# A change to a kernel

A Trainium2 kernel in raw Bass. Each change is traced through the code before it is run; then its result is given, and at the end why.

## The inputs

From the reference program:

~~~python
kernel_name = 'mk_perceiver_d1_seqx_r2_9a9650'
~~~

The reference program's inputs, by name, type and shape:

~~~text
x: float32 [16, 64, 512]
ctx_768: float32 [16, 1601, 384]
L0_xattn_ln1_g: float32 [512]
L0_xattn_ln1_b: float32 [512]
L0_xattn_ln2_g: float32 [384]
L0_xattn_ln2_b: float32 [384]
L0_xattn_Wq: float32 [512, 512]
L0_xattn_bq: float32 [512]
L0_xattn_Wk: float32 [384, 512]
L0_xattn_bk: float32 [512]
L0_xattn_Wv: float32 [384, 512]
L0_xattn_bv: float32 [512]
L0_xattn_Wo: float32 [512, 512]
L0_xattn_bo: float32 [512]
L0_attn_Wq: float32 [512, 512]
L0_attn_bq: float32 [512]
L0_attn_Wk: float32 [512, 512]
L0_attn_bk: float32 [512]
L0_attn_Wv: float32 [512, 512]
L0_attn_bv: float32 [512]
L0_attn_Wo: float32 [512, 512]
L0_attn_bo: float32 [512]
L0_attn_rel_emb: float32 [1023, 32]
L0_ffn_W1: float32 [2048, 512]
L0_ffn_b1: float32 [2048]
L0_ffn_W2: float32 [512, 2048]
L0_ffn_b2: float32 [512]
~~~

## The kernel

This version passes the check below. Parts that the changes do not touch are left out, as marked.

~~~python
from contextlib import ExitStack
import concourse.bass as bass
from concourse import mybir
F32 = mybir.dt.float32
F16 = mybir.dt.float16
BF16 = mybir.dt.bfloat16
ALU = mybir.AluOpType
ACT = mybir.ActivationFunctionType
AX = mybir.AxisListType
P = 128
def build_program(nc, A, out):
    B, L, D = A["x"].shape
    _, S, DC = A["ctx_768"].shape
    E = A["L0_xattn_Wq_turned"].shape[0]
    ROWS = B * L
    NT = ROWS // P
    KD, KC, KE = D // P, DC // P, E // P
    FT = S // P
    TAIL = S - FT * P
    NJ = FT + 1
    NP = B // 2
    CH = 4
# ... lines 23 to 28 stand in the diff
    WARM = 40
    LF = 2
    SMALL_AT = 6
# ... lines 32 to 34 left out
    with ctx:
        def sb(name, shape, dt=F32):
            return ctx.enter_context(nc.sbuf_tensor(name, shape, dt))
        def sem(name):
            return ctx.enter_context(nc.semaphore(name))
        bank = [ctx.enter_context(nc.psum_tensor(f"bank{i}", [P, 512], F32)) for i in range(2)]
        s_ps = ctx.enter_context(nc.psum_tensor("s_ps", [P, 2048], F32))
        scores_ps = [s_ps[:, 0:1024], s_ps[:, 1024:2048]]
        u_ps = ctx.enter_context(nc.psum_tensor("u_ps", [P, 512], F32))
        max_ps = ctx.enter_context(nc.psum_tensor("max_ps", [P, 512], F32))
        ones_f = sb("ones_f", [P, P])
        ident_f = sb("ident_f", [P, P])
# ... lines 47 to 50 left out
        for key, n in (("xattn_ln1_g", KD), ("xattn_ln1_b", KD), ("xattn_bq", KE), ("xattn_bk", KE),
                       ("xattn_ln2_g", KC), ("xattn_ln2_b", KC), ("xattn_bv", KE), ("attn_bq", KD),
                       ("attn_bk", KD), ("ffn_b1", A["L0_ffn_W1_turned"].shape[1] // P)):
# ... lines 54 to 70 left out
        area = sb("area", [P, AREA // 4])
        def carve(at, shape, dt=F32):
            size = 1
            for n in shape[1:]:
                size *= n
            size *= mybir.dt.size(dt)
            assert at % 4 == 0 and at + size <= AREA, (at, size)
            v = area[0:shape[0], at // 4:(at + size + 3) // 4]
            v = v if dt == F32 else v.bitcast(dt)
            if len(shape) > 2:
                letters = "abcde"[:len(shape) - 1]
                v = v.rearrange(f"p ({' '.join(letters)}) -> p {' '.join(letters)}", **{l: n for l, n in zip(letters[1:], shape[2:])})
            return v, at + (size + 3) // 4 * 4
        at = 0
        xwo, at = carve(at, [P, KE, D])
        wvT, at = carve(at, [P, KE, DC])
        wqT, at = carve(at, [P, KE, D])
        wkT, at = carve(at, [P, KE, DC + 1])
        wqk, at = carve(at, [P, KD, DC + 1])
# ... lines 90 to 92 left out
        products, _ = carve(free, [P, D])
        xwvo, at = carve(at, [P, KC, D])
# ... lines 95 to 98 left out
        abv, _ = carve(at, [P, D])
        xvo_bias, at = carve(at, [P, D])
        F = A["L0_ffn_W1_turned"].shape[1]
        KF = F // P
        H = D // A["L0_attn_rel_emb_turned"].shape[0]
        DH = D // H
        HC = P // DH
        HP = H // 2
        REL = 2 * L
        MAXP = (A["L0_attn_rel_emb_turned"].shape[1] + 1) // 2
        rows16, at = carve(at, [P, 5, H])
        relT, at = carve(at, [P, REL])
        xbo, at = carve(at, [P, D])
        abo, at = carve(at, [P, D])
        fb2, at = carve(at, [P, D])
        small, at = carve(at, [P, 80])
        DENSE_BIG = at
        WPIECE = 4 * F // 4
        wsum_raw, _ = carve(0, [P, 4, WPIECE])
        def pair(shape, dt=F32):
            nonlocal at
            v0, at = carve(at, shape, dt)
            v1, at = carve(at, shape, dt)
            return [v0, v1]
        a_sb, at = carve(at, [P, KC, ROWS])
        raw = pair([P, 2, NJ, DC])
        y, free = carve(at - 2 * NJ * DC * 4, [P, NT, D])
        padded, free = carve(free, [P, KE, 32])
# ... lines 127 to 133 stand in the diff
        mv = pair([P, NS, 2])
        ve = pair([P, NS])
        rs = pair([P, NS])
        negmu = pair([P, NS])
        mx, at = carve(at, [P, NCH])
        mone, at = carve(at, [P, 1])
        mq, at = carve(at, [P, 1])
        ebias, at = carve(at, [P, 1])
# ... lines 142 to 147 stand in the diff
        awq, at = carve(at, [P, KD, D])
        awk, at = carve(at, [P, KD, D])
        awv, at = carve(at, [P, KD, D])
        awo, at = carve(at, [P, KD, D])
        cnat, at = carve(at, [P, DC])
        assert at <= DENSE_KEPT
        at = DENSE_BIG
        w1T, at = carve(at, [P, KD, F], F16)
        w2T, at = carve(at, [P, KF, D], F16)
        wraw = pair([P, WPIECE])
        ln2_mv, at = carve(at, [P, NT, 2])
        ln2_r, at = carve(at, [P, NT])
        yn, at = carve(at, [P, D])
        yT, at = carve(at, [P, KD, P])
        q2T, at = carve(at, [P, KD, P])
        k2T, at = carve(at, [P, KD, P])
        v2, at = carve(at, [P, 2, D // 2])
        gs, at = carve(at, [P, H, REL])
        rsk, at = carve(at, [P, H, L])
        ssb, at = carve(at, [P, H, L])
        psb, at = carve(at, [P, H, L])
        ptT, at = carve(at, [P, HP, P])
        ctxT, at = carve(at, [P, KD, P])
        zn, at = carve(at, [P, D])
        zh, at = carve(at, [P, KD, P], F16)
        zl, at = carve(at, [P, KD, P], F16)
        xb2, at = carve(at, [P, D])
        xc, at = carve(at, [P, D])
        wraw += [carve(at + i * WPIECE * 4, [P, WPIECE])[0] for i in range(2)]
        gf, at = carve(at, [P, KF, P])
        gh, at = carve(at, [P, KF, P], F16)
        gl, at = carve(at, [P, KF, P], F16)
        ot, _ = carve(at, [P, D])
        wneg, at = carve(at, [P, WPIECE], F16)
# ... lines 182 to 186 left out
        skew = nc.dram_tensor("skew", (P, H * REL), F32, kind="Internal").ap()
        ws, wr, ww = bank[0], bank[1], max_ps
        hbank = [s_ps[:, 512 * i:512 * (i + 1)] for i in range(HC)]
        gbank = [scores_ps[1][:, 0:512], scores_ps[1][:, 512:1024]]
        names = []
# ... lines 192 to 204 stand in the diff
                    "y_ready y_turned yT_taken").split()
        names += ("q_ps q_taken k_ps k_taken v_ps v_taken relative_ps relative_taken skew_stored skew_loaded").split()
        names += ("att_scores_ps clip_done radd_done rowmax_done rowsub_done rowexp_done rowsum_done row_scale_step "
                    "probs_ready probs_turned probs_taken values_ps values_taken att_out_ps att_out_taken ln2_stats "
                    "ln2_moments ln2_var ln2_rstd z_ready residual2_ready").split()
        names += ("z_turned z_high_ready z_low_ready hidden_ps gelu_done gelu_high_ready gelu_low_ready0 "
# ... lines 211 to 216 stand in the diff
        ctx_in = A["ctx_768"]
        tb = [s_ps[:, 512 * i:512 * (i + 1)] for i in range(4)]
        xb3 = [bank[0], bank[1], max_ps]
# ... lines 220 to 226 stand in the diff
        FBANK = [wr, ww, wr, ww]
        W_BUF = [0, 1, 2, 3, 0, 1, 0, 1]
        W_AFTER = {4: 0, 5: 1, 6: 4, 7: 5}
        NW = 8
# ... lines 231 to 234 left out
        def at_least(eng, semaphore, value):
            if not (isinstance(value, int) and value <= 0):
                eng.wait_ge(semaphore, value)
        def stat_at(u, j):
            return 4 * (j // 2) + 2 * u + j % 2 if j < FT else 2 * FT + u
        POOL_NORMS = 3 * (NB - 1) + 2
        def tiles_of(b):
# ... lines 242 to 248 stand in the diff
        out_rows = out.rearrange("b l d -> (b l) d")
        def rows(t):
            return slice(t * P, (t + 1) * P) if isinstance(t, int) else bass.ds(t * P, P)
# ... lines 252 to 258 left out
        def _(sp):
            sp.dma_start(wkT[:, :, 0:DC], A["L0_xattn_Wk_turned"].rearrange("(c p) d -> p c d", p=P)).then_inc(s["wkT_loaded"], 16)
            sp.dma_start(wqT[:, :, :], A["L0_xattn_Wq_turned"].rearrange("(c p) d -> p c d", p=P)).then_inc(s["wqT_loaded"], 16)
            sp.dma_start(vec[:, :], A["columns"]).then_inc(s["vec_loaded"], 16)
            sp.dma_start(ln2_b, A["L0_xattn_ln2_b"].partition_broadcast(P)).then_inc(s["rows_b_loaded"], 16)
            sp.dma_start(ln1_b, A["L0_xattn_ln1_b"].partition_broadcast(P)).then_inc(s["rows_b_loaded"], 16)
            for t in range(NT):
                sp.dma_start(x_sb[:, t, :], A["x"].rearrange("b l d -> (b l) d")[t * P:(t + 1) * P, :]).then_inc(x_loaded[t // (NT // 2)], 16)
            def load_pair(p, k):
                b = p % 2
                for u in range(2):
                    if 2 * k < FT:
                        full = ctx_in[2 * p + u, 0:FT * P, :].rearrange("(p j) d -> p j d", j=FT)
                        sp.dma_start(raw[b][:, u, 2 * k:2 * k + 2, :], full[:, 2 * k:2 * k + 2, :]).then_inc(raw_loaded[b][k], 16)
                    else:
                        sp.dma_start(raw[b][0:TAIL, u, FT, :], ctx_in[2 * p + u, FT * P:S, :]).then_inc(raw_loaded[b][k], 16)
# ... lines 275 to 288 stand in the diff
                src = w_piece(i)
                sp.dma_start(wsum_raw[:, i % 4, :].rearrange("p (c e) -> p c e", c=src.shape[1]), src).then_inc(wsum_loaded[i % 4], 16)
            sp.wait_ge(s["a_ready"], 2 * KC)
            sp.wait_ge(s["xvo_ps"], XVO_ROW + 1)
            for i in range(4):
                load_for_sum(i)
# ... lines 295 to 307 stand in the diff
            def load_w(i):
                if i in W_AFTER:
                    sp.wait_ge(s["ternary_done"], W_AFTER[i] + 1)
                src = w_piece(i)
                sp.dma_start(wraw[W_BUF[i]].rearrange("p (c e) -> p c e", c=src.shape[1]), src).then_inc(wraw_loaded[W_BUF[i]], 16)
            sp.wait_ge(s["tile_weighted"], NJ * (NP - 1))
            load_w(0)
            load_w(1)
            sp.wait_ge(s["chunk_scored"], NCH * NP)
# ... lines 317 to 322 stand in the diff
                             half.partition_broadcast(L)).then_inc(s["abv_loaded"], 16)
            load_w(4)
            load_w(5)
            def skew_store(t):
                at_least(sp, s["radd_done"], t)
                sp.wait_ge(s["relative_taken"], HC * (t + 1))
                sp.dma_start(skew, gs.rearrange("p h r -> p (h r)")).then_inc(s["skew_stored"], 16)
            def skew_load(t):
                sp.wait_ge(s["skew_stored"], 16 * (t + 1))
                for v in range(2):
                    src = bass.AP(tensor=skew.tensor, offset=v * L * H * REL + L - 1, ap=[[H * REL - 1, L], [REL, H], [1, L]])
                    sp.dma_start(rsk[v * L:(v + 1) * L, :, :], src).then_inc(s["skew_loaded"], 16)
            def store(t):
                wait_alone(sp, s["out_ready"], t + 1)
                sp.dma_start(out_rows[rows(t), :], ot).then_inc(s["stored"], 16)
# ... lines 338 to 347 left out
            sp.wait_ge(s["stored"], 16 * NT)
        @block.gpsimd
        def _(pool):
            pool.memset(ones_f[:, :], 1.0).then_inc(s["consts_ready"], 1)
# ... lines 352 to 356 left out
            for i in range(2):
                sl = slice(NT // 2 * i, NT // 2 * (i + 1))
                pool.wait_ge(s["ln_var"], i + 1)
                pool.tensor_tensor(ln_r[:, sl], ln_ve[:, sl], minus_half[:, 0:NT // 2], ALU.pow).then_inc(s["ln_rstd"], 1)
            def rstd(p, g):
                b, n = p % 2, 4 if g < NB - 1 else 2
                sl = slice(4 * g, 4 * g + n)
                pool.wait_ge(s["var_ready"], NB * p + g + 1)
                pool.tensor_tensor(rs[b][:, sl], ve[b][:, sl], minus_half[:, 0:n], ALU.pow).then_inc(s["rstd_ready"], 1)
                pool.wait_ge(s["negmu_ready"], NB * p + g + 1)
                pool.wait_ge(s["rstd_ready"], NB * p + g + 1)
            def norm(p, j, u):
                b, i, m = p % 2, stat_at(u, j), P if j < FT else TAIL
                pool.tensor_scalar(raw[b][0:m, u, j, :], raw[b][0:m, u, j, :], negmu[b][0:m, i:i + 1], rs[b][0:m, i:i + 1],
# ... lines 371 to 377 stand in the diff
                    pool.wait_ge(s["x_biased"], 1)
                    for t in (2 * (p - 3), 2 * (p - 3) + 1):
                        pool.tensor_tensor(x_sb[:, t, :], x_sb[:, t, :], xbo, ALU.add).then_inc(s["x_biased"], 1)
            for p in range(NP):
# ... lines 382 to 393 left out
            def dense(t, proj, att, ffn):
                if proj:
                    pw(VE1, RS1, t, "ln1_var", "ln1_rstd")
                if att:
                    pool.wait_ge(s["ln2_var"], t)
# ... lines 399 to 404 stand in the diff
        @block.scalar
        def _(act):
            act.wait_ge(s["vec_loaded"], 16)
            for c in range(KD):
                act.wait_ge(s["query_weights_ps"], c + 1)
                act.activation(wqk[:, c, :], tb[c][:, 0:DC + 1], ACT.Identity, bias=0.0, scale=col("xattn_ln1_g", c)).then_inc(s["query_weights_out"], 1)
            def rows_out(h):
                for t in range(NT // 2 * h, NT // 2 * (h + 1)):
                    act.wait_ge(s["xT_ready"], t + 1)
                    act.copy(yT_all[:, :, t * P:(t + 1) * P], xb3[t % 3][:, :].rearrange("p (c r) -> p c r", c=KD)).then_inc(s["yT_out"], 1)
            def xvo_out(i, src):
                act.wait_ge(s["xvo_ps"], i + 1)
                if i < XVO_ROW:
                    if i == 0:
                        act.wait_ge(s["sv_ready"], 1)
                    act.activation(xwvo[:, i, :], src[:, :], ACT.Identity, bias=0.0, scale=col("xattn_ln2_g", i)).then_inc(s["xvo_taken"], 1)
                else:
                    act.copy(xvo_bias, src[:, :]).then_inc(s["xvo_taken"], 1)
            act.wait_ge(s["part_rows_ps"], 1)
            act.copy(part_rows[:, 0:DC + 1], u_ps[:, 0:DC + 1]).then_inc(s["part_rows_out"], 1)
            rows_out(0)
            act.wait_ge(s["query_weights_ps"], KD + 2)
            act.copy(u_const[:, :], u_ps[:, 8:8 + KC]).then_inc(s["query_weights_out"], 1)
            act.copy(c_const[:, :], u_ps[:, 16:17]).then_inc(s["query_weights_out"], 1)
            rows_out(1)
            def magnitude(i, half):
                if half == 0:
                    act.wait_ge(wsum_loaded[i % 4], 16 * (i // 4 + 1))
# ... lines 433 to 447 stand in the diff
                           (s_ps[:, CH * P:FT * P], slice(CH * P, FT * P)))[part]
                act.activation(pb[:, sl], src, ACT.Exp, bias=ebias[:, :], scale=1.0,
                               accum_out=zs[:, part:part + 1]).then_inc(s["exp_done"], 1)
            def pt_out(q, g):
                n = min(CH, NJ - CH * g)
# ... lines 453 to 457 left out
                act.copy(pT[0:m, o:o + n, :], max_ps[0:m, 0:n * P].rearrange("p (s k) -> p s k", k=P)).then_inc(s["pt_taken"], 1)
            def context_out(r):
                act.wait_ge(s["pt_turned"], PT_COUNT[r, NCH] + 1)
                act.copy(cT[:, :, r * P:(r + 1) * P], max_ps[:, 0:KC * P].rearrange("p (c q) -> p c q", c=KC)).then_inc(s["pt_taken"], 1)
            for p in range(NP + 2):
                q, r = p - 1, p - 2
# ... lines 464 to 470 stand in the diff
                            if j == 1:
                                exps(q, 0)
# ... lines 473 to 478 stand in the diff
                        context_out(r)
                    if 2 <= p < 6 and 2 <= b < 6:
# ... lines 481 to 492 left out
            def pt_out(t):
                for i in range(2):
                    act.wait_ge(s["probs_turned"], 2 * t + i + 1)
                    at_least(act, s["values_ps"], t)
                    act.copy(ptT[:, 4 * i:4 * i + 4, :].rearrange("p a b -> p (a b)"), gbank[i]).then_inc(s["probs_taken"], 1)
            def yT_out(t):
                act.wait_ge(s["y_turned"], t + 1)
                at_least(act, s["v_ps"], t)
                act.copy(yT.rearrange("p a b -> p (a b)"), ws[:, :]).then_inc(s["yT_taken"], 1)
# ... lines 502 to 539 left out
        def _(pe):
# ... lines 541 to 557 left out
            def query_constants():
# ... lines 559 to 562 left out
                pe.matmul(u_ps[:, 16:17], part_rows[:, DC:DC + 1].to_broadcast([P, P]), ones_f[:, 0:1], start=True,
                          stop=True).then_inc(s["query_weights_ps"], 1)
            def const_row():
                pe.wait_ge(s["query_weights_out"], KD)
                for c in range(KD):
                    ins = pe.matmul(tb[3][:, c * P:(c + 1) * P], wqk[:, c, DC:DC + 1].to_broadcast([P, P]), ident_f[:, :], start=True, stop=True)
                ins.then_inc(s["crow_ps"], 1)
            def fold(h, m, dst):
                if m == 0:
                    pe.wait_ge(s["yT_out"], NT // 2 * (h + 1))
                    pe.wait_ge(s["query_weights_out"], OUT_C)
                for c in range(KD):
                    ins = pe.matmul(dst[:, :], wqk[:, c, m * P:(m + 1) * P], yT_all[:, c, h * 512:(h + 1) * 512], start=(c == 0), stop=(c == KD - 1))
                ins.then_inc(s["folded_ps"], 1)
            def xvo(i, dst):
# ... lines 578 to 581 left out
                else:
                    for e in range(KE):
                        ins = pe.matmul(dst[:, :], sv_vec[:, e:e + 1].to_broadcast([P, P]), xwo[:, e, :], start=(e == 0), stop=(e == KE - 1))
                ins.then_inc(s["xvo_ps"], 1)
            def extra(j):
                kind, i = EXTRA[j]
                dst = (u_ps, max_ps)[j % 2]
                if kind == "fold":
# ... lines 590 to 598 stand in the diff
            pe.wait_ge(s["query_bias_ready"], 1)
            for e in range(KE):
                ins = pe.matmul(u_ps[32 * e:32 * (e + 1), 0:DC + 1], padded[:, e, :], wkT[:, e, :], start=True, stop=True)
# ... lines 602 to 608 left out
            fold(0, 2, tb[2])
            def turn(p, j):
                b, m, g = p % 2, P if j < FT else TAIL, j // 2
# ... lines 612 to 640 stand in the diff
                                        x[:, u, c, 0:n], start=(c == 0), stop=(c == KC - 1))
                ins.then_inc(s["chunk_scored"], 1)
            def turn_probs(q, g):
                n = min(CH, NJ - CH * g)
                m = P if n == CH else TAIL
                at_least(pe, s["pt_taken"], PT_COUNT[q, g])
                if (q, g) == (SMALL_AT - 1, 2):
                    pe.wait_ge(s["small_step"], 4)
                if q == 0 and g == 0:
                    pe.wait_ge(s["xvo_taken"], WO_OUT + XVO_ROW)
# ... lines 651 to 654 left out
            def weighted(q, j):
# ... lines 656 to 658 left out
                if j % CH == 0:
                    pe.wait_ge(s["pt_taken"], PT_COUNT[q, j // CH] + 1)
# ... lines 661 to 664 left out
            def small_sums(q):
                pe.wait_ge(s["pt_taken"], PT_COUNT[q, 1] + 1)
                pe.wait_ge(s["wsum_done"], 2 * NW)
                pe.matmul(max_ps[:, REL:REL + 2 * NW], ones_f[:, :], sm(WSUM, 2 * NW), start=True, stop=True).then_inc(s["small_ps"], 1)
                pe.wait_ge(s["b1_step"], 1)
                pe.transpose(max_ps[0:1, 2 * P:3 * P], sm(BMAX), ident_f[:, :]).then_inc(s["small_ps"], 1)
            def spread_b1():
                pe.wait_ge(s["b1_step"], 2)
                pe.matmul(max_ps[:, 3 * P:3 * P + 2], ones_f[0:1, :], small[0:1, 44:46], start=True, stop=True).then_inc(s["small_ps"], 1)
            def turn_context(r):
                pe.wait_ge(s["pt_taken"], PT_COUNT[r, NCH])
                pe.wait_ge(s["context_scaled"], r + 1)
                for c in range(KC):
                    ins = pe.transpose(max_ps[:, c * P:(c + 1) * P], cnat[:, c * P:(c + 1) * P], ident_f[:, :])
                ins.then_inc(s["pt_turned"], 1)
            for p in range(NP + 2):
                q, r = p - 1, p - 2
# ... lines 682 to 690 stand in the diff
                        turn_probs(q, (3, 5, 6).index(b) + 1)
                    if p == SMALL_AT and b == 4:
                        small_sums(q)
# ... lines 694 to 708 left out
            pe.wait_ge(s["dense_loaded"], 16 * 4)
# ... lines 710 to 773 left out
            def q_or_k(t, dst, w, done, ffn):
                pe.wait_ge(s["yT_taken"], t + 1)
                if ffn:
                    pe.wait_ge(s["gelu_done"], KF * (t - LF) + (12 if w is awq else 16))
# ... lines 778 to 783 left out
                for c in range(KD):
                    ins = pe.matmul(ws[:, :], ctxT[:, c, :], awo[:, c, :], start=(c == 0), stop=(c == KD - 1))
                ins.then_inc(s["att_out_ps"], 1)
# ... lines 787 to 793 stand in the diff
                    for h in range(HC):
                        ins = pe.matmul(hbank[h][:, c * REL:(c + 1) * REL], q2T[h * DH:(h + 1) * DH, c, :], relT[h * DH:(h + 1) * DH, :],
                                        start=True, stop=True)
# ... lines 797 to 853 left out
        def _(dve):
# ... lines 855 to 895 left out
            def row_stats(h):
# ... lines 897 to 904 left out
                dve.tensor_scalar(ln_ve[:, half[0]:half[-1] + 1], ln_mv[:, half[0]:half[-1] + 1, 1], 1.0 + EPS, EPS * EPS, ALU.mult,
                                  ALU.add).then_inc(s["ln_var"], 1)
            def row_norm(h):
                dve.wait_ge(s["ln_rstd"], h + 1)
                for t in range(NT // 2 * h, NT // 2 * (h + 1)):
                    dve.tensor_scalar(y[:, t, :], x_sb[:, t, :], ln_mv[:, t, 0:1], ln_r[:, t:t + 1], ALU.subtract,
                                      ALU.mult).then_inc(s["ln_done"], 1)
# ... lines 912 to 917 left out
            def weights(h, c, src):
                dve.wait_ge(s["folded_ps"], KC * h + c + 1)
                dve.tensor_scalar(a_sb[:, c, h * 512:(h + 1) * 512], src[:, :], u_const[:, c:c + 1], cols("xattn_ln2_g", c), ALU.add,
                                  ALU.mult).then_inc(s["a_ready"], 1)
            def query_constants():
                dve.wait_ge(s["crow_ps"], 1)
                dve.wait_ge(s["ln_done"], NT)
                for t in range(NT):
                    at_least(dve, s["cq_sums"], t)
                    dve.tensor_tensor_reduce(yw, y[:, t, :], tb[3][:, :], 1.0, 0.0, ALU.mult, ALU.add, cq[:, t:t + 1]).then_inc(s["cq_sums"], 1)
# ... lines 928 to 933 stand in the diff
            dve.wait_ge(s["xvo_loaded"], 32)
            row_sum(2, wvT, ln2_b)
            dve.tensor_tensor(sv_vec[:, :], row_sums[:, 2, :], vector("xattn_bv"), ALU.add).then_inc(s["sv_ready"], 1)
            def own_norm(p, g):
                b, i = p % 2, stat_at(1, 2 * g + 1)
                dve.wait_ge(s["negmu_ready"], NB * p + g + 1)
                dve.wait_ge(s["rstd_ready"], NB * p + g + 1)
                dve.tensor_scalar(raw[b][:, 1, 2 * g + 1, :], raw[b][:, 1, 2 * g + 1, :], negmu[b][:, i:i + 1], rs[b][:, i:i + 1], ALU.add,
# ... lines 942 to 948 stand in the diff
                dve.wait_ge(s["cq_ready"], 1)
                dve.wait_ge(s["pair_max"], p + 1)
                dve.tensor_scalar(mq[:, :], mone[:, :], cq[:, p:p + 1], None, ALU.add).then_inc(s["max_shifted"], 1)
                dve.wait_ge(s["max_shifted"], p + 1)
                dve.tensor_scalar(ebias[:, :], mq[:, :], cq[:, p:p + 1], -1.0, ALU.subtract, ALU.mult).then_inc(s["exp_bias_ready"], 1)
            def reciprocal(q):
                dve.wait_ge(s["exp_done"], 3 * (q + 1))
                dve.tensor_reduce(zt[:, :], zs[:, :], AX.X, ALU.add).then_inc(s["sums_added"], 1)
                dve.wait_ge(s["sums_added"], q + 1)
                dve.reciprocal(rz[:, q % 2:q % 2 + 1], zt[:, :]).then_inc(s["reciprocal_ready"], 1)
            def context(r):
                dve.wait_ge(s["tile_weighted"], NJ * (r + 1))
                dve.wait_ge(s["reciprocal_ready"], r + 1)
                at_least(dve, s["pt_turned"], PT_COUNT[r - 1, NCH] + 1 if r >= 1 else 0)
                dve.tensor_scalar(cnat, u_ps[:, 0:DC], rz[:, r % 2:r % 2 + 1], None, ALU.mult).then_inc(s["context_scaled"], 1)
# ... lines 964 to 968 left out
            def small_values():
                dve.wait_ge(s["small_ps"], 2)
                for w in range(2):
                    link(dve.tensor_reduce(sm(WSCALE + w), max_ps[:, REL + NW * w:REL + NW * (w + 1)], AX.X, ALU.add))
                dve.tensor_reduce(small[0:1, 44:45], max_ps[0:1, 2 * P:3 * P], AX.X, ALU.max).then_inc(s["b1_max_step"], 1)
                dve.tensor_reduce(small[0:1, 45:46], max_ps[0:1, 2 * P:3 * P], AX.X, ALU.max).then_inc(s["b1_max_step"], 1)
# ... lines 975 to 987 left out
            dve.tensor_reduce(sm(BMAX), vec[:, VEC["ffn_b1"][0]:VEC["ffn_b1"][0] + KF], AX.X, ALU.max, apply_absolute_value=True).then_inc(s["b1_step"], 1)
            def ternary(i):
# ... lines 990 to 994 left out
                dst = w1T[:, i, :] if i < NW // 2 else w2T[:, 4 * i - 16:4 * i - 12, :].rearrange("p c e -> p (c e)")
# ... lines 996 to 998 left out
            for p in range(NP + 2):
                q, r = p - 1, p - 2
                for b in range(NB):
# ... lines 1002 to 1005 left out
                    if p < NP and b in (3, 5):
                        chunk_max(p, (b - 3) // 2)
                    if p == SMALL_AT and b == 5:
                        scale_of_hidden()
                    first = NJ * p + LEAD + sum(STATS_AT[:b])
                    for w in range(first, min(first + STATS_AT[b], NJ * NP)):
                        stats(w)
# ... lines 1013 to 1018 stand in the diff
                        context(r)
                    if 0 <= q < NP and b == 2:
                        reciprocal(q)
                    if p == NP and b >= NB - 2:
                        ternary(b - NB + 2)
                    pn, g = (p, b + 1) if b < NB - 1 else (p + 1, 0)
# ... lines 1025 to 1027 left out
            def layer_norm(t, src, dst, stat, mvc, vec_, rsc, names):
                a, b, c_, d_, e_ = names
                dve.bn_stats(sm(stat, 6), src).then_inc(s[a], 1)
# ... lines 1031 to 1033 left out
                dve.tensor_scalar(sm(vec_), sm(mvc + 1), EPS, None, ALU.add).then_inc(s[c_], 1)
                dve.wait_ge(s[d_], t + 1)
                dve.tensor_scalar(dst, src, sm(mvc), sm(rsc), ALU.subtract, ALU.mult).then_inc(s[e_], 1)
            def softmax_a(t):
                dve.wait_ge(s["att_scores_ps"], t + 1)
                at_least(dve, s["rowexp_done"], t)
                dve.tensor_scalar(ssb.rearrange("p (h c) b -> p h (c b)", h=HC), s_ps[:, :].rearrange("p (h n) -> p h n", h=HC)[:, :, 0:KD * L], 1e5, -1e5, ALU.min, ALU.max).then_inc(s["clip_done"], 1)
                dve.wait_ge(s["clip_done"], t + 1)
                dve.wait_ge(s["skew_loaded"], 32 * (t + 1))
                dve.tensor_tensor(ssb, ssb, rsk, ALU.add).then_inc(s["radd_done"], 1)
# ... lines 1044 to 1107 left out
            def dense(t, proj, att, ffn):
# ... lines 1109 to 1126 left out
                if t == 0:
                    dve.wait_ge(s["abv_loaded"], 32)
# ... lines 1129 to 1140 left out
def kernel(**inputs):
# ... lines 1142 to 1147 left out
    given = {name: _np.asarray(a) for name, a in inputs.items()}
    laid = {name: given[name] for name in ("x", "ctx_768", "L0_xattn_ln1_b", "L0_xattn_ln2_b", "L0_xattn_Wo", "L0_xattn_bo",
                                           "L0_attn_Wq", "L0_attn_Wk", "L0_attn_Wv", "L0_attn_Wo", "L0_attn_bv", "L0_attn_bo", "L0_ffn_b2")}
# ... lines 1151 to 1156 stand in the diff
    nc = _bacc.Bacc("TRN2", target_bir_lowering=False, num_devices=1)
    arrays, args = {}, {}
    for name, a in laid.items():
        a = _np.ascontiguousarray(a)
        arrays[f"in_{name}_dram"] = a
        args[name] = nc.dram_tensor(f"in_{name}_dram", a.shape, _mybir.dt.from_np(a.dtype), kind="ExternalInput").ap()
# ... lines 1163 to 1165 left out
~~~

## The check

Each version is built for the chip and then run in the instruction-level simulator with its race detector on. The run must end, and the outputs must be finite and agree with the reference within bounds. A version can fail by a data race, a semaphore race, a deadlock, NaN or inf, wrong values, a read of memory that it has not written, or a refusal by the build. The simulator fills memory that was never written with NaN and refuses most reads of bytes that still belong to an earlier tile.

## Change 1, to the kernel above

~~~diff
--- before.py
+++ after.py
@@ -23,6 +23,8 @@
     NCH = (NJ + CH - 1) // CH
     NL = (NJ + 1) // 2
     LEAD = 6
+    GIVEN = (1, 2)
+    TURNED = [j for j in range(NJ) if j // CH not in GIVEN]
     STATS_AT = [0, 2, 2, 2, 2, 2, 3]
     NB = (NJ + 1) // 2
     NK = FT * P + TAIL
@@ -127,7 +129,7 @@
         part_rows, free = carve(free, [P, 512])
         assert free <= at
         xT = pair([P, 2, KC, CH * P])
-        yw, _ = carve(at - 2 * KC * CH * P * 4, [P, D])
+        yw = fb2
         pb, at = carve(at, [P, NK])
         NS = 2 * NJ
         st = pair([P, NS, 6])
@@ -142,6 +144,8 @@
         zs, at = carve(at, [P, 3])
         zt, at = carve(at, [P, 1])
         rz, at = carve(at, [P, 2])
+        xT_tail, at = carve(at, [P, 2, KC, TAIL])
+        factors = fb2
         pT = yT_all[:, KC, :].rearrange("p (s k) -> p s k", k=P)
         NSLOT = ROWS // P
         at = 0
@@ -192,13 +196,13 @@
         names += ("consts_ready ident_ready padding_set vec_loaded vec_ready rows_b_loaded wqT_loaded wkT_loaded "
                     "xvo_loaded").split()
         names += ("ln_stat ln_aggr ln_var ln_rstd ln_done xT_ready yT_out").split()
-        names += ("query_weights_ps query_weights_out crow_ps cq_products cq_sums cq_ready folded_ps a_ready xvo_ps "
+        names += ("query_weights_ps query_weights_out mean_ps a_centred crow_ps cq_products cq_sums cq_ready folded_ps a_ready xvo_ps "
                     "xvo_taken padding_zeroed row_summed key_bias_ready query_bias_ready sv_ready part_rows_ps part_rows_out").split()
         names += ("key_stats_done key_moments_done negmu_ready var_ready rstd_ready key_normed key_normed_v key_turned "
-                    "turned_copied").split()
+                    "turned_copied factors_ps factors_copied").split()
         names += ("chunk_scored chunk_max pair_max max_shifted exp_bias_ready exp_done sums_added reciprocal_ready "
                     "pt_turned pt_taken tile_weighted context_scaled").split()
-        names += ("dense_loaded rows_loaded abv_loaded zeros_done small_ps b1_step b1_max_step "
+        names += ("dense_loaded fb2_loaded rows_loaded abv_loaded zeros_done small_ps b1_step b1_max_step "
                     "small_step wsum_done wthr_ready neg_done ternary_done "
                     "x_biased").split()
         names += ("xattn_ps xattn_taken residual_ready ln1_stats ln1_moments ln1_var ln1_rstd "
@@ -211,6 +215,7 @@
                     "gelu_low_ready1 ffn_out_ps out_ready stored").split()
         s = {n: sem(n) for n in names}
         raw_loaded = [[sem(f"raw_loaded{b}{k}") for k in range(NL)] for b in range(2)]
+        given_loaded = [sem(f"given_loaded{c}") for c in GIVEN]
         x_loaded = [sem(f"x_loaded{h}") for h in range(2)]
         wsum_loaded = [sem(f"wsum_loaded{i}") for i in range(4)]
         wraw_loaded = [sem(f"wraw_loaded{i}") for i in range(4)]
@@ -220,7 +225,8 @@
         OUT_C = KD + 2
         XVO_ROW, WO_OUT = KC, 1
         EXTRA = {j: ("fold", j) for j in range(KC)}
-        EXTRA |= {KC + i: ("xvo", i) for i in range(XVO_ROW + 1)}
+        EXTRA |= {KC + h: ("mean", h) for h in range(2)}
+        EXTRA |= {KC + 2 + i: ("xvo", i) for i in range(XVO_ROW + 1)}
         PT_USES = [(k, q, g) for k in range(NP + 2) for q, g in ((k - 1, 0), (k - 2, NCH), (k - 1, 1), (k - 1, 2), (k - 1, 3))
                    if 0 <= q < NP]
         PT_COUNT = {(q, g): i for i, (k, q, g) in enumerate(PT_USES)}
@@ -242,7 +248,10 @@
             return range(2 * b, min(2 * b + 2, NJ))
         def score_of(ch):
             return s_ps[:, ch * CH * P:(ch + 1) * CH * P] if ch < NCH - 1 else max_ps[:, 0:TAIL]
-        tbank = [bank[0], bank[1], s_ps[:, 1536:2048]]
+        tbank = [bank[0], bank[1]]
+        factors_bank = s_ps[:, 1536:2048]
+        def slot(ch):
+            return xT_tail if ch == NCH - 1 else xT[ch % 2]
         def wait_alone(eng, semaphore, value):
             eng.wait_ge(s["ident_ready"], 1)
             eng.wait_ge(semaphore, value)
@@ -275,14 +284,25 @@
             def load_next(p, k):
                 sp.wait_ge(s["tile_weighted"], NJ * (p - 2) + min(2 * k + 2, NJ))
                 load_pair(p, k)
+            def load_given(p, ch):
+                at_least(sp, s["chunk_scored"], NCH * (p - 1) + 2 if ch == 1 else NCH * p + 1)
+                i = GIVEN.index(ch)
+                for u in range(2):
+                    sp.dma_start(xT[ch % 2][:, u, :, :], A["ctx_turned"][2 * p + u].rearrange("(c d) k -> d c k", d=P)[:, :, i * CH * P:(i + 1) * CH * P]
+                                 ).then_inc(given_loaded[i], 16)
             for k in range(NL):
                 load_pair(0, k)
+            load_given(0, 1)
             sp.dma_start(wvT, A["L0_xattn_Wv_turned"].rearrange("(c p) d -> p c d", p=P)).then_inc(s["xvo_loaded"], 16)
             sp.dma_start(xwo, A["L0_xattn_Wo"].rearrange("(c p) e -> p c e", p=P)).then_inc(s["xvo_loaded"], 16)
             sp.wait_ge(s["xT_ready"], NT)
             sp.wait_ge(s["cq_sums"], NT)
-            for k in range(NL):
+            for k in range(3):
                 load_pair(1, k)
+            load_given(0, 2)
+            for k in range(3, NL):
+                load_pair(1, k)
+            load_given(1, 1)
             def load_for_sum(i):
                 if i >= 4:
                     sp.wait_ge(s["wsum_done"], 2 * (i - 3))
@@ -295,13 +315,17 @@
             first_rel = MAXP - L
             for h in range(HC):
                 sp.dma_start(relT[h * DH:(h + 1) * DH, :], A["L0_attn_rel_emb_turned"][:, first_rel:first_rel + REL]).then_inc(s["rows_loaded"], 16)
-            for dst, key in ((xbo, "xattn_bo"), (abo, "attn_bo"), (fb2, "ffn_b2")):
+            for dst, key in ((xbo, "xattn_bo"), (abo, "attn_bo")):
                 sp.dma_start(dst, A["L0_" + key].partition_broadcast(P)).then_inc(s["rows_loaded"], 16)
+            load_given(1, 2)
             for p in range(2, NP):
                 for k in range(NL):
                     load_next(p, k)
+                    if k == 2:
+                        load_given(p, 1)
                     if p in (4, 5) and k in (2, 5):
                         load_for_sum(2 * p - 4 + (k - 2) // 3)
+                load_given(p, 2)
             sp.wait_ge(s["wsum_done"], 2 * NW)
             for dst, key in ((awq, "attn_Wq"), (awk, "attn_Wk"), (awv, "attn_Wv"), (awo, "attn_Wo")):
                 sp.dma_start(dst, A["L0_" + key].rearrange("(c p) e -> p c e", p=P)).then_inc(s["dense_loaded"], 16)
@@ -317,6 +341,8 @@
             load_w(2)
             load_w(3)
             sp.wait_ge(s["x_biased"], 1)
+            sp.wait_ge(s["chunk_max"], NCH * NP)
+            sp.dma_start(fb2, A["L0_ffn_b2"].partition_broadcast(P)).then_inc(s["fb2_loaded"], 16)
             for o in range(2):
                 half = A["L0_attn_bv"].rearrange("(c o n) -> o c n", o=2, n=P)[o]
                 sp.dma_start(abv[o * L:(o + 1) * L, 0:D // 2].rearrange("p (c n) -> p c n", n=P),
@@ -371,7 +397,7 @@
                                    ALU.add, ALU.mult).then_inc(s["key_normed"], 1)
             def with_bias(p):
                 if p == 2:
-                    pool.wait_ge(s["rows_loaded"], 16 * (HC + 3))
+                    pool.wait_ge(s["rows_loaded"], 16 * (HC + 2))
                     pool.wait_ge(s["xvo_taken"], WO_OUT + XVO_ROW)
                     pool.tensor_tensor(xbo, xbo, xvo_bias, ALU.add).then_inc(s["x_biased"], 1)
                 else:
@@ -399,6 +425,8 @@
                     pool.tensor_tensor(ln2_r[:, t - 1:t], sm(VE2), minus_half[:, 0:1], ALU.pow).then_inc(s["ln2_rstd"], 1)
                 if ffn:
                     pool.wait_ge(s["att_out_taken"], t - LF + 1)
+                    if t == LF:
+                        pool.wait_ge(s["fb2_loaded"], 16)
                     at_least(pool, s["out_ready"], t - LF)
                     pool.tensor_tensor(xb2, tile(t - LF), fb2, ALU.add).then_inc(s["residual2_ready"], 1)
             run_dense(pool, dense)
@@ -433,15 +461,20 @@
                 part = wsum_raw[:, i % 4, half * WPIECE // 2:(half + 1) * WPIECE // 2]
                 act.activation(part, part, ACT.Abs, bias=0.0, scale=1.0, accum_out=sm(WSUM + 2 * i + half)).then_inc(s["wsum_done"], 1)
             def evacuate(p, j):
-                c, m = NCH * p + j // CH, P if j < FT else TAIL
-                if c == 1:
+                m = P if j < FT else TAIL
+                if p == 0 and j == TURNED[1]:
                     act.wait_ge(s["cq_sums"], NT)
-                at_least(act, s["chunk_scored"], c - 1)
+                at_least(act, s["chunk_scored"], NCH * (p - 1) + 3 if j < FT else NCH * p)
                 for u in range(2):
-                    i = 2 * (NJ * p + j) + u
+                    i = 2 * (len(TURNED) * p + TURNED.index(j)) + u
                     act.wait_ge(s["key_turned"], i + 1)
-                    act.copy(xT[c % 2][:, u, :, (j % CH) * P:(j % CH) * P + m],
-                             tbank[i % 3][:, 0:KC * P].rearrange("p (c k) -> p c k", c=KC)[:, :, 0:m]).then_inc(s["turned_copied"], 1)
+                    act.copy(slot(j // CH)[:, u, :, (j % CH) * P:(j % CH) * P + m],
+                             tbank[i % 2][:, 0:KC * P].rearrange("p (c k) -> p c k", c=KC)[:, :, 0:m]).then_inc(s["turned_copied"], 1)
+            def factors_out(p, ch):
+                i = len(GIVEN) * p + GIVEN.index(ch)
+                act.wait_ge(s["factors_ps"], i + 1)
+                at_least(act, s["chunk_max"], NCH * p + 2 if ch == GIVEN[1] else NCH * (p - 1) + 3)
+                act.copy(factors, factors_bank).then_inc(s["factors_copied"], 1)
             def exps(q, part):
                 act.wait_ge(s["exp_bias_ready"], q + 1)
                 src, sl = ((s_ps[:, 0:CH * P], slice(0, CH * P)), (max_ps[:, 0:TAIL], slice(FT * P, NK)),
@@ -464,7 +497,8 @@
                 for b in range(NB):
                     for j in tiles_of(b):
                         if p < NP:
-                            evacuate(p, j)
+                            if j in TURNED:
+                                evacuate(p, j)
                             if p == 0 and j in EXTRA and EXTRA[j][0] == "xvo":
                                 xvo_out(EXTRA[j][1], (u_ps, max_ps)[j % 2])
                         if 0 <= q < NP and j in (1, 2):
@@ -473,6 +507,8 @@
                                 exps(q, 1)
                             else:
                                 exps(q, 2)
+                    if p < NP and b in (3, 5):
+                        factors_out(p, GIVEN[(b - 3) // 2])
                     if 0 <= q < NP and b in (1, 3, 5, 6):
                         pt_out(q, (1, 3, 5, 6).index(b))
                     if 0 <= r and b == 2:
@@ -590,9 +626,14 @@
                     if i >= 2:
                         pe.wait_ge(s["a_ready"], KC + i - 1)
                     fold(1, i, dst)
+                elif kind == "mean":
+                    pe.wait_ge(s["a_ready"], KC + i + 2)
+                    for c in range(KC):
+                        ins = pe.matmul(dst[:, :], ones_f[:, :], a_sb[:, c, i * 512:(i + 1) * 512], start=(c == 0), stop=(c == KC - 1))
+                    ins.then_inc(s["mean_ps"], 1)
                 else:
                     if i < 2:
-                        pe.wait_ge(s["a_ready"], KC + i + 2)
+                        pe.wait_ge(s["a_centred"], KC * (i + 1))
                     else:
                         pe.wait_ge(s["xvo_taken"], WO_OUT + i - 2)
                     xvo(i, dst)
@@ -612,29 +653,42 @@
                 if p == 0 and j == 0:
                     pe.wait_ge(s["yT_out"], NT)
                 for u in range(2):
-                    i = 2 * (NJ * p + j) + u
-                    if i == 2:
-                        pe.wait_ge(s["cq_sums"], NT)
+                    i = 2 * (len(TURNED) * p + TURNED.index(j)) + u
                     if j % 2 and u:
                         pe.wait_ge(s["key_normed_v"], (NB - 1) * p + g + 1)
                     else:
                         pe.wait_ge(s["key_normed"], POOL_NORMS * p + 3 * g + 2 * (j % 2) + u + 1)
-                    at_least(pe, s["turned_copied"], i - 2)
+                    at_least(pe, s["turned_copied"], i - 1)
                     for c in range(KC):
-                        ins = pe.transpose(tbank[i % 3][:, c * P:c * P + m], raw[b][0:m, u, j, c * P:(c + 1) * P], ident_f[0:m, 0:m])
+                        ins = pe.transpose(tbank[i % 2][:, c * P:c * P + m], raw[b][0:m, u, j, c * P:(c + 1) * P], ident_f[0:m, 0:m])
                     ins.then_inc(s["key_turned"], 1)
+            def spread_factors(p, ch):
+                i = len(GIVEN) * p + GIVEN.index(ch)
+                if i == 0:
+                    pe.wait_ge(s["cq_sums"], NT)
+                pe.wait_ge(s["rstd_ready"], NB * p + 2 * ch + 2)
+                at_least(pe, s["factors_copied"], i)
+                for j in range(CH):
+                    for u in range(2):
+                        at = stat_at(u, CH * ch + j)
+                        ins = pe.matmul(factors_bank[u * L:(u + 1) * L, j * P:(j + 1) * P], rs[p % 2][:, at:at + 1].to_broadcast([P, L]),
+                                        ident_f[:, :], start=True, stop=True)
+                ins.then_inc(s["factors_ps"], 1)
             def scores(p, ch):
-                x = xT[(NCH * p + ch) % 2]
+                x = slot(ch)
                 n = CH * P if ch < NCH - 1 else TAIL
                 if ch == 0 and p in (0, NP // 2):
-                    pe.wait_ge(s["a_ready"], KC * (1 + p // (NP // 2)))
+                    pe.wait_ge(s["a_centred"], KC * (1 + p // (NP // 2)))
                 if ch < NCH - 1:
                     at_least(pe, s["exp_done"], 3 * p - 2 if ch == 0 else 3 * p)
                 elif p:
                     pe.wait_ge(s["pt_taken"], PT_COUNT[p - 1, 3] + 1)
                 else:
                     pe.wait_ge(s["xvo_taken"], WO_OUT + XVO_ROW)
-                pe.wait_ge(s["turned_copied"], 2 * (NJ * p + min(CH * (ch + 1), NJ)))
+                if ch in GIVEN:
+                    pe.wait_ge(given_loaded[GIVEN.index(ch)], 32 * (p + 1))
+                else:
+                    pe.wait_ge(s["turned_copied"], 2 * len(TURNED) * p + (2 * CH if ch == 0 else 2 * len(TURNED)))
                 for c in range(KC):
                     for u in range(2):
                         ins = pe.matmul(score_of(ch)[u * L:(u + 1) * L, 0:n], a_sb[:, c, (2 * p + u) * L:(2 * p + u + 1) * L],
@@ -682,9 +736,12 @@
                 for b in range(NB):
                     if p < NP:
                         for j in tiles_of(b):
-                            turn(p, j)
+                            if j in TURNED:
+                                turn(p, j)
                             if p == 0 and j in EXTRA:
                                 extra(j)
+                        if b in (3, 5):
+                            spread_factors(p, GIVEN[(b - 3) // 2])
                     if 0 <= r and b == 2:
                         turn_context(r)
                     if 0 <= q < NP and b in (3, 5, 6):
@@ -787,7 +844,7 @@
             def relative(t):
                 pe.wait_ge(s["q_taken"], KD * (t + 1))
                 if t == 0:
-                    pe.wait_ge(s["rows_loaded"], 16 * (HC + 3))
+                    pe.wait_ge(s["rows_loaded"], 16 * (HC + 2))
                 at_least(pe, s["clip_done"], t)
                 at_least(pe, s["probs_taken"], 2 * (t - 1))
                 for c in range(KD):
@@ -928,6 +985,11 @@
                 dve.wait_ge(s["cq_sums"], NT)
                 dve.wait_ge(s["query_weights_out"], OUT_C)
                 dve.tensor_scalar(cq[:, :], cq[:, :], c_const[:, :], SCALE, ALU.add, ALU.mult).then_inc(s["cq_ready"], 1)
+            def centre(h, src):
+                dve.wait_ge(s["mean_ps"], h + 1)
+                for c in range(KC):
+                    dve.scalar_tensor_tensor(out=a_sb[:, c, h * 512:(h + 1) * 512], in0=src[:, :], scalar=-1.0 / DC, in1=a_sb[:, c, h * 512:(h + 1) * 512],
+                                             op0=ALU.mult, op1=ALU.add).then_inc(s["a_centred"], 1)
             query_constants()
             for c in range(KC):
                 weights(0, c, tb[c])
@@ -942,7 +1004,11 @@
                                   ALU.mult).then_inc(s["key_normed_v"], 1)
             def chunk_max(p, ch):
                 dve.wait_ge(s["chunk_scored"], NCH * p + ch + 1)
-                dve.tensor_reduce(mx[:, ch:ch + 1], score_of(ch), AX.X, ALU.max).then_inc(s["chunk_max"], 1)
+                if ch in GIVEN:
+                    dve.wait_ge(s["factors_copied"], len(GIVEN) * p + GIVEN.index(ch) + 1)
+                    dve.tensor_tensor_reduce(score_of(ch), score_of(ch), factors, 1.0, -3.0e38, ALU.mult, ALU.max, mx[:, ch:ch + 1]).then_inc(s["chunk_max"], 1)
+                else:
+                    dve.tensor_reduce(mx[:, ch:ch + 1], score_of(ch), AX.X, ALU.max).then_inc(s["chunk_max"], 1)
             def exp_bias(p):
                 dve.wait_ge(s["chunk_max"], NCH * (p + 1))
                 dve.tensor_reduce(mone[:, :], mx[:, :], AX.X, ALU.max).then_inc(s["pair_max"], 1)
@@ -1013,6 +1079,8 @@
                     for j in tiles_of(b):
                         if p == 0 and j in EXTRA and EXTRA[j][0] == "fold":
                             weights(1, EXTRA[j][1], (u_ps, max_ps)[j % 2])
+                        if p == 0 and j in EXTRA and EXTRA[j][0] == "mean":
+                            centre(EXTRA[j][1], (u_ps, max_ps)[j % 2])
                     if p == SMALL_AT and b == 4:
                         small_values()
                     if 0 <= r and b == 1:
@@ -1151,6 +1219,9 @@
     for name in ("L0_xattn_Wq", "L0_xattn_Wk", "L0_xattn_Wv", "L0_ffn_W1", "L0_ffn_W2"):
         laid[name + "_turned"] = turned(given[name])
     laid["L0_attn_rel_emb_turned"] = turned(given["L0_attn_rel_emb"][::-1])
+    keys = given["ctx_768"].shape[1] // P
+    laid["ctx_turned"] = given["ctx_768"][:, :keys * P, :].reshape(-1, P, keys, given["ctx_768"].shape[2])[:, :, 4:12, :].transpose(0, 3, 2, 1).reshape(
+        given["ctx_768"].shape[0], given["ctx_768"].shape[2], 8 * P)
     laid["columns"] = turned(_np.concatenate([given["L0_" + name].reshape(-1, P) for name in
                                               ("xattn_ln1_g", "xattn_ln1_b", "xattn_bq", "xattn_bk", "xattn_ln2_g", "xattn_ln2_b",
                                                "xattn_bv", "attn_bq", "attn_bk", "ffn_b1")]))
~~~

### Trace

1. Hunks in order.
- Constants `GIVEN`, `TURNED`.
- `yw` moves from the end of `xT[1]` to `fb2`. `xT_tail` is carved, and `factors` also aliases `fb2`.
- Semaphores `mean_ps`, `a_centred`, `factors_ps`, `factors_copied`, `fb2_loaded` and `given_loaded[2]` are added.
- `EXTRA` gains two "mean" entries; xvo shifts by two.
- `tbank` shrinks to two banks; `s_ps[:,1536:2048]` becomes `factors_bank`.
- SP gets `load_given`; the `fb2` load moves late; `rows_loaded` counts drop by one.
- ACT: `evacuate` runs only for turned tiles; `factors_out` is new.
- PE: mean matmuls, `spread_factors`, new waits in `turn` and `scores`.
- DVE: `centre`, and a multiplying `chunk_max`.
- Host: `ctx_turned`.

2. Shapes. `STATS_AT` has seven entries summing to 13, so NJ=13, FT=12, NB=7, NCH=4. `xb3` and `yT_all` give KD=4, NT=8, ROWS=1024. DC+1 fits a bank and every transposed tile uses `KC*P`, so KC=3 fits. L=64, NP=8. TURNED = [0,1,2,3,12].

3. Is the algebra right? Host: context row p*12+j goes to column (j-4)*128+p, and SP's `"(p j) d -> p j d"` has the same order. `centre` subtracts the mean of a over DC, so the mean of raw x drops out and only rstd is left. Chunks 0 and 3 use normalised x with zero mean, so centring does not change them. `spread_factors` computes the sum over k of rs[k]*ident[k,n] = rs[n] on partitions u*64 to u*64+63, columns j*128+p, which matches the score layout. It fills all 512 columns and both halves.

4. Mean extras. j=3 (mean 0) writes `max_ps` after `a_ready` >= 5, so `weights(1,1)` has read `max_ps`, and half 0 is complete. j=4 (mean 1) writes `u_ps` after `a_ready` >= 6. xvo 0 at j=5 reuses `max_ps` after `a_centred` >= 3; xvo 1 at j=6 reuses `u_ps` after 6. xvo 2 and 3 wait `xvo_taken` 1 and 2. `centre` reads and writes `a_sb` after `mean_ps`, whose matmuls followed `a_ready`, so the same-engine read-after-write is covered too. It has one PSUM input, which is legal. `scores` waits `a_centred` 3 and 6 at p=0 and 4.

5. xT slots. Chunk 1 uses `xT[1]`: load p waits `chunk_scored` 4(p-1)+2, meaning scores(p-1,1) is done. Chunk 2 uses `xT[0]`: load waits 4p+1. Evacuation of chunk 0 waits 4(p-1)+3. The tail buffer waits 4p. For p=0, 1, 7 the loads of chunk 1 wait nothing, 2, 26. Each next reader is behind `given_loaded` 32(p+1). Can a later load's increments fill that count? Load p+1 waits for scores(p,ch), which already passed the wait, so no mixing of increments.

6. Early bytes of `xT[1]`: `load_given(0,1)` goes out with no wait. The old printed overlay there was `yw`, now gone to `fb2`. No other printed early carve reaches it; the start of the `free` used by `products` is left out.

7. `fb2`. `yw` is written by DVE until `cq_sums` 8. The first `factors` write follows `factors_ps`, and PE waited `cq_sums` NT before it. factors_out(p,1) waits `chunk_max` 4(p-1)+3 and (p,2) waits 4p+2, each the previous reader. The final DMA waits `chunk_max` 32 and Pool waits `fb2_loaded` before its use at t==LF. `rows_loaded` now receives HC+2 DMAs, and both printed waits agree.

8. `factors_bank`. PE waits `factors_copied` i before filling i, so ACT's read of fill i-1 is complete. `tb[3]` was last read under `cq_sums`. The rs wait 7p+2ch+2 gives 7p+4 and 7p+6, the groups 2ch and 2ch+1 of the chunk. Overwriting rs for p+2 follows raw loads gated by `tile_weighted` of pair p, which lie behind its maxima.

9. Two transpose banks. i runs 10p to 10p+9. `turned_copied` >= i-1 means copy i-2 is done, the last user of bank i%2. The scores waits are 10p+8 (chunk 0) and 10p+10 (tail). Does the tighter ring stall PE at turn(p,1)? It needs evacuation (p,0), gated on 4(p-1)+3. The old ring required that same evacuation at j=1, u=1, before leaving the block, so scores(p-1,2) already had to precede it.

10. Do SP waits close a cycle? At p=0, SP loads raw(1,0..2), then waits `chunk_scored` 1. DVE stats in iteration 0 reach w=18, pair 1 tile 5, exactly k=2. Tiles 6 and 7 are wanted in iteration 1, b=1. `load_given(1,2)` waits 5; raw(2,0) is needed by DVE at iteration 1, b=4, and chunk 0 is turned at b=1. For p>=2, the wait after k=2 is on scores(p-1,1), while k=3 is first wanted in iteration p. No cycle appears, though the exact placement of `scores` is left out.

11. ACT at b=5 waits `chunk_max` 4p+2; DVE does chunk_max(p,1) at b=5 after `factors_copied` 2p+1, issued by ACT at b=3. On ACT's side `turn_probs(q,2)` needs only the b=3 `pt_out`.

12. Removed waits: PE no longer waits for norms of tiles 4 to 11 while `weighted` reads those raw tiles. Pool's are covered by turn(p,12), which waits the last `key_normed` of pair p. DVE's (5,7,9,11 at u=1) are covered for p<7 by turn(p+1,1), waiting 6(p+1)+1. For p=7 no later turn exists. The chain is then own_norm, later exp_bias on the DVE queue, `exp_bias_ready`, `exp_done`, `pt_taken`, `weighted`. The Trainium skill's PSUM page calls the VectorE queue strict FIFO. The later DVE increment therefore stands behind the norm. Any direct wait in `weighted` is in lines left out.

13. In-place `chunk_max`: PSUM fp32 output, one PSUM input and one SBUF input, as the PSUM page of the Trainium skill permits. ACT's exps follow `exp_bias_ready`, behind `chunk_max`. The seed -3.0e38 is finite and below every score.

14. Space: `xT_tail` adds 24*TAIL bytes, under 3.1 KB; AREA is left out, so no total can be formed. Late overlays `wraw[2]` and `wraw[3]` wait `chunk_scored` 32, after every xT reader. PSUM stays at eight banks.

15. Weighing: nothing printed breaks. The riskiest access is `weighted` on the DVE-normalised tiles of the last pair, closed by the `exp_bias_ready` chain, with AREA and the hidden `scores` placement as residual doubt. The forecast is a pass.

Verdict before the run: it passes the check (chance of passing: 75 in 100).

### Result

The version passed the check. It also gave the right result on a Trainium2 chip.

## Why change 1 passed

A near version failed with a data race:

~~~text
RaceCondition: Single-core race (core 0)
WRITE(area) without proper synchronization with prior op WRITE(area) that updates given_loaded1 to 16, but this WRITE only waited on given_loaded1 >= 0. The prior op is SDMA packets on HWDGE queue of SP (qSPDynamicHW) engines 0,1,2,3,4,5,6,7,8,9,10,11,12,13,14,15 (#27 on engine 0).
Prior Instruction I-79 :  SP DMACopy out=[dt.float32@area_set+38696:[[44528, 128], [512, 3], [1, 512]]] in=[dt.float32@in_ctx_turned_dram_set:[[1024, 128], [131072, 3], [1, 512]]] queue=qSPDynamicHW mode=Copy oob_is_err=True cce_op=AluOpType.bypass single_packet=False ant_dge_precooked=True  update:S[given_loaded1]+=16
[cut]
~~~

From that version to this one:

~~~diff
--- before.py
+++ after.py
@@ -130,5 +130,5 @@
         assert free <= at
         xT = pair([P, 2, KC, CH * P])
-        yw, _ = carve(at - 2 * KC * CH * P * 4, [P, D])
+        yw = fb2
         pb, at = carve(at, [P, NK])
         NS = 2 * NJ
~~~

The easiest place to break is the first bytes of `xT[1]`. `load_given(0, 1)` has no wait at p=0, because `at_least` gets NCH*(0-1)+2 = -2. It therefore writes `xT[1]` while DVE's `query_constants` may still be running `tensor_tensor_reduce(yw, ...)`.

In the near version `yw` was carved at `at - 2 * KC * CH * P * 4`. That is the start of `xT[1]`, 2048 bytes per partition that the u=0 copy also fills. The message names that copy: it writes 3 runs of 512 floats and is the first +16 on `given_loaded1`, the semaphore of chunk 1. The other write is cut from the message; it is likely DVE's `yw` write.

`yw = fb2` removes the overlap. The new home is free. `fb2` is now loaded only after `chunk_max` reaches NCH*NP = 32. Its other use, `factors`, is first written after `factors_ps`, and PE issues those matmuls only after `pe.wait_ge(s["cq_sums"], NT)`.

The deciding rule comes from the message: a write by a DMA on SP's queue and an engine's write to the same bytes need a wait between them. The skill's overview likewise calls unsynchronised access to the same memory a real hazard. The version before this change wrote `xT` only by ACT copies, with `act.wait_ge(s["cq_sums"], NT)` before chunk 1. The near version was not run on a chip.

The trace in hindsight. The forecast was right. Step 6 decided it: the chunk 1 load has no wait, and `yw` no longer lies under it. Step 7 closed the new home in `fb2`. Step 1 is false in "from the end of `xT[1]`": subtracting 12288 bytes from the end of the pair gives the start of `xT[1]`. The other recounted numbers hold, among them 2 and 26 in step 5, w=18 in step 10 and 32 in step 7. Steps 6, 10, 11, 12 and 14 leaned on left-out lines: the start of `products`, the placement of `scores`, the waits in `weighted`, and AREA. The pass settles the space and, in the simulator, the order; the chip run shows only one right result.

To carry over. When a buffer once filled by a gated engine copy is filled by an early DMA instead, list every scratch view carved over its bytes. For each one, check that a wait orders its last use before the DMA or its first use after every reader of the buffer, or that it has moved to bytes free for its whole life.
